# A change to a kernel

A Trainium2 kernel in raw Bass. Each change is traced through the code before it is run; then its result is given, and at the end why.

## The inputs

From the reference program:

~~~python
kernel_name = 'mk_vit_tower_d2_tok_img1024_r4_6803d2'
~~~

The reference program's inputs, by name, type and shape:

~~~text
x: float32 [16, 3, 96, 96]
L0_tok_W: float32 [768, 256]
L0_attn_fwd_Wz: float32 [4, 256, 256]
L0_attn_fwd_bz: float32 [4, 256]
L0_attn_fwd_Wh: float32 [4, 256, 256]
L0_attn_fwd_bh: float32 [4, 256]
L0_attn_bwd_Wz: float32 [4, 256, 256]
L0_attn_bwd_bz: float32 [4, 256]
L0_attn_bwd_Wh: float32 [4, 256, 256]
L0_attn_bwd_bh: float32 [4, 256]
L0_attn_fusion_W: float32 [256, 512]
L0_attn_fusion_b: float32 [256]
L0_attn_ln_gamma: float32 [256]
L0_attn_ln_beta: float32 [256]
L0_ffn_gate_w: float32 [8, 256]
L0_ffn_gate_up_proj: float32 [8, 2048, 256]
L0_ffn_down_proj: float32 [8, 256, 1024]
L1_attn_wq: float32 [8, 256, 64]
L1_attn_wk: float32 [8, 256, 64]
L1_attn_wv: float32 [8, 256, 64]
L1_attn_wo: float32 [8, 64, 256]
L1_attn_w_lr: float32 [256, 2]
L1_attn_w_target: float32 [256, 256]
L1_attn_w_gates: float32 [256, 8]
L1_attn_rms_w: float32 [256]
L1_ffn_ln1_g: float32 [256]
L1_ffn_ln1_b: float32 [256]
L1_ffn_w1: float32 [1024, 256]
L1_ffn_b1: float32 [1024]
L1_ffn_ln2_g: float32 [1024]
L1_ffn_ln2_b: float32 [1024]
L1_ffn_w2: float32 [256, 1024]
L1_ffn_b2: float32 [256]
~~~

## The kernel

This version passes the check below. Parts that the changes do not touch are left out, as marked.

~~~python
from contextlib import ExitStack
import concourse.bass as bass
from concourse import mybir
F32 = mybir.dt.float32
F32R = mybir.dt.float32r
ALU = mybir.AluOpType
ACT = mybir.ActivationFunctionType
AX_X = mybir.AxisListType.X
P = 128
B, S = 16, 36
T = B * S
H = 256
KH = H // P
NT = T // 2
# ... lines 15 to 19 left out
UNITS = 4
STEPS = L * UNITS
E = 8
I = 1024
KI = I // P
HEADS, DH = 8, 64
AT = 2 * S
NAT = T // AT
# ... lines 28 to 40 left out
V_BZ, V_BH, V_GAM, V_BET, V_FB, V_RMS = 0, 16, 32, 34, 36, 38
V_L1G, V_L1B, V_B1, V_GB2, V_B2, V_N = 40, 42, 44, 52, 68, 70
LN_IN = 0
LN_GRU = 2
LN_MOE = 18
LN_ATT = 20
LN_MLP = 22
LN_OUT = 24
LN_ALL = 24
def tower(nc, patches, w_tok, w_gru, w_fus, vecs, w_gate, w_up, w_down, w_qkv, w_gates, w_o, w_1, w_2, slots, mixed, mixed_more, out):
    with ExitStack() as ctx:
        def sb(name, shape, dt=F32):
            return ctx.enter_context(nc.sbuf_tensor(name, shape, dt))
        def sem(name):
            return ctx.enter_context(nc.semaphore(name))
        bank = ctx.enter_context(nc.psum_tensor("bank", [P, 8, 512], F32))
# ... lines 57 to 60 left out
        vec = sb("vec", [P, V_N])
        wr = sb("wr", [P, KH, E])
        wqkv = xp[:].rearrange("p k t -> p (k t)")[:, 0:KH * 3 * HEADS * DH].rearrange("p (k n) -> p k n", k=KH)
        wga = sb("wga", [P, KH, HEADS])
# ... lines 65 to 82 left out
        xn = sb("xn", [P, KH, T])
        zz = [sb(f"zz{i}", [P, KH, NT]) for i in range(2)]
        aa = [sb(f"aa{i}", [P, KH, NT]) for i in range(2)]
        tt = [sb(f"tt{i}", [P, KH, NT]) for i in range(2)]
        gru_y = sb("gru_y", [P, UNITS, KH, NT])
        gru_x = sb("gru_x", [P, UNITS, KH, NT])
        yy = [gru_y[:, i] for i in range(UNITS)]
        xx = [gru_x[:, i] for i in range(UNITS)]
        sq = [sb(f"sq{i}", [P, KH, NT]) for i in range(2)]
# ... lines 92 to 99 left out
        ac = scratch[:, 0:KH * NT]
        ysum = [scratch[:, i * NT:(i + 1) * NT] for i in range(2)]
        s_load = {n: sem("s_load_" + n) for n in
                  ("wg0", "wg1", "wg2", "wg3", "wf", "vec", "wr", "wqkv", "wga", "wo", "w1", "w2")}
# ... lines 104 to 109 left out
        s_cen = sem("s_cen")
# ... lines 111 to 117 left out
        s_bc = sem("s_bc")
        s_norm = sem("s_norm")
        s_aff = sem("s_aff")
# ... lines 121 to 138 left out
        def unit(s):
            return s // UNITS, s % UNITS, s % 2, (s % UNITS) // 2
        def spread_bank(i):
            return 5 + i % 2
        def spreads(i):
            return i + 1 if i < LN_MOE else i - 1
        def mean_bank(i):
            if i == LN_MOE - 1:
                return 3
            if LN_GRU <= i < LN_MOE:
# ... lines 149 to 159 stand in the diff
            return ((4, 7), (2, 3))[m][n]
        def half(n):
            return slice(n * NT, (n + 1) * NT)
        def ln_source(i):
            if LN_GRU <= i < LN_MOE:
                return yy[(i - LN_GRU) % UNITS]
            return h[:, :, half(i % 2)]
        def ln_target(i):
            if LN_GRU <= i < LN_MOE:
# ... lines 169 to 175 stand in the diff
        xg = [x[:].rearrange("p k t -> p (k t)")[:, 0:KH * C].rearrange("p (k t) -> p k t", t=C) for x in tt]
        mx1 = sb("mx1", [TT, 6]); keys = sb("keys", [TT, E, 6]); pr = sb("pr", [TT, E, 6]); prs = sb("prs", [TT, E, 6]); ex = sb("ex", [TT, E, 6])
        sel = sb("sel", [TT, 2, E, 6]); den = sb("den", [TT, 6]); dest = sb("dest", [TT, 2, E, 6])
        msk = sb("msk", [TT, E, 6], mybir.dt.bfloat16); incl = sb("incl", [TT, E, 6], mybir.dt.bfloat16)
        place = sb("place", [TT, 2, 6], mybir.dt.int32)
        before = sb("before", [TT, TT]); not_before = sb("not_before", [TT, TT], mybir.dt.bfloat16)
# ... lines 182 to 199 left out
        zero16 = sb("zero16", [P, NT], mybir.dt.bfloat16)
# ... lines 201 to 208 left out
        s_flag = sem("s_flag"); s_bt = sem("s_bt"); s_add = sem("s_add")
# ... lines 210 to 218 left out
        qt, kt = [x[:].rearrange("p u k t -> p (u k t)").rearrange("p (m t) -> p m t", t=T) for x in (gru_x, gru_y)]
        vt = wdn2[0:AT].rearrange("p i k n -> p (i k n)").rearrange("p (t n) -> p t n", t=NAT)
        ot = wgf[:, 4 * T:8 * T].rearrange("p (m t) -> p m t", t=T)
        gex = sb("gex", [AT, NAT, HEADS])
        sc, pt = [[x[0:AT].rearrange("p k t -> p (k t)").rearrange("p (e t) -> p e t", t=AT) for x in b]
# ... lines 224 to 229 stand in the diff
        s_wo = sem("s_wo"); s_ha = sem("s_ha")
        q1 = arena[:, 0:2048].rearrange("p (k n) -> p k n", k=KH)
        q2 = arena[:, 2048:4096].rearrange("p (k n) -> p k n", k=KI)
        w1 = wup[1][:, 0, :].rearrange("p (k n) -> p k n", k=KH)
        w2 = wup[1][:, 1, :].rearrange("p (k n) -> p k n", k=KI)
# ... lines 235 to 237 left out
        xh, xl = [[arena[:, 4096 + (2 * n + c) * KH * NT:4096 + (2 * n + c + 1) * KH * NT]
                   .rearrange("p (k t) -> p k t", t=NT) for n in range(2)] for c in range(2)]
        gy = [wgf[:, n * KI * NT:(n + 1) * KI * NT].rearrange("p (k t) -> p k t", t=NT) for n in range(2)]
# ... lines 241 to 252 left out
        def _(sp):
            w_rows, x_rows = [x.rearrange("(k p) n -> p k n", p=P) for x in (w_tok, patches)]
            for g, ks in enumerate(FIRST_ROWS):
                sp.dma_start(wt[:, ks, :], w_rows[:, ks, :]).then_inc(s_in[g], 16)
                sp.dma_start(xp[:, ks, half(0)], x_rows[:, ks, half(0)]).then_inc(s_in[g], 16)
            for g in range(2):
                ks = slice(3 * g, 3 * g + 3)
                sp.dma_start(xp[:, ks, half(1)], x_rows[:, ks, half(1)]).then_inc(s_in[len(FIRST_ROWS) + g], 16)
            sp.dma_start(vec[:], vecs).then_inc(s_load["vec"], 16)
            for l in range(L):
                sp.dma_start(wg[:, l], w_gru[l].rearrange("d g (k p) n -> p d g k n", p=P)).then_inc(s_load[f"wg{l}"], 16)
                if l == 0:
                    sp.dma_start(wf[:], w_fus.rearrange("(k p) n -> p k n", p=P)).then_inc(s_load["wf"], 16)
            sp.dma_start(wr[:], w_gate.rearrange("(k p) n -> p k n", p=P)).then_inc(s_load["wr"], 16)
            sp.wait_ge(s_empty, 3)
            for u in range(CT):
                sp.dma_start(slots.rearrange("(g u p) n -> p u g n", u=CT, p=TT)[:, u],
                             empty[:, u:u + 1, :].broadcast_to([TT, E * PASSES, ROW])).then_inc(s_clear, 16)
            for table in sums:
                sp.dma_start(table.rearrange("(g p) n -> p g n", p=TT),
                             empty[:, 0:1, 0:H].broadcast_to([TT, (T + SPARE) // TT, H])).then_inc(s_clear, 16)
# ... lines 274 to 290 left out
            sp.dma_start(wqkv, w_qkv.rearrange("(k p) n -> p k n", p=P)).then_inc(s_load["wqkv"], 16)
            sp.dma_start(wo, w_o.rearrange("(k p) n -> p k n", p=P)).then_inc(s_load["wo"], 16)
            sp.dma_start(wga[:], w_gates.rearrange("(k p) n -> p k n", p=P)).then_inc(s_load["wga"], 16)
# ... lines 294 to 303 left out
            def back_load(c):
                for n in range(2):
                    sp.dma_start(back[:, n * JT:(n + 1) * JT, :],
                                 sums[c][n * NT:(n + 1) * NT, :].rearrange("(j p) n -> p j n", p=TT)).then_inc(s_back[n], 16)
# ... lines 308 to 311 left out
            with sp.If(sp.value_load(flag[0:1, 0:1]) > 0):
                sp.wait_ge(s_add, 2)
# ... lines 314 to 321 left out
            sp.dma_start(w1, w_1.rearrange("(k p) n -> p k n", p=P)).then_inc(s_load["w1"], 16)
            sp.dma_start(w2, w_2.rearrange("(k p) n -> p k n", p=P)).then_inc(s_load["w2"], 16)
# ... lines 324 to 328 left out
        def _(pool):
# ... lines 330 to 342 left out
            pool.affine_select(out=cmask[:], in_=cmask[:], compare_op=ALU.is_gt, fill=0.0, base=0,
                               pattern=[[1, AT]], channel_multiplier=-1).then_inc(s_const, 1)
# ... lines 345 to 353 left out
            def power(i):
                pool.wait_ge(s_ve, i + 1)
                if 2 <= i < LN_MOE or i >= LN_MLP:
                    pool.wait_ge(s_bc, spreads(i - 2))
# ... lines 358 to 361 left out
            def edge(s):
                at = 0 if s % 2 == 0 else S - 1
                pool.wait_ge(s_clip, s + 1)
                pool.memset(ac[:, at::S], 0.0).then_inc(s_edge, 1)
# ... lines 366 to 415 left out
            for k in range(KI):
                pool.tensor_tensor(w2[:, k, :], q2[:, k, :].bitcast(F32),
                                   vec[:, V_GB2 + 2 * k:V_GB2 + 2 * k + 1].broadcast_to([P, H]), ALU.mult).then_inc(s_gam, 1)
            for i in range(LN_MLP, LN_OUT):
                power(i)
            for n in range(2):
                i = LN_OUT + n
                pool.wait_ge(s_st, i - 1)
                to = sq[i % 2][:, 0, :]
                for m in range(1, KI):
# ... lines 426 to 428 left out
                    pool.tensor_tensor(to, gsq[n][:, 0, :] if m == 1 else to, gsq[n][:, m, :], ALU.add)\
# ... lines 430 to 432 left out
        def _(pe):
            def stay_warm(count, b=7, rows=P):
                for _ in range(count):
                    pe.matmul(bank[0:rows, b, 0:NT], zero16[:, 0:rows], zero16[:], start=True, stop=True)
            def ln_mean(i, src):
                for k in range(KH):
                    last = pe.matmul(bank[:, mean_bank(i), 0:NT], avg[:], src[:, k, :], start=(k == 0), stop=(k == KH - 1))
                last.then_inc(s_mean, 1)
            def ln_square(i):
                added = LN_GRU <= i < LN_MOE - 2
                if added:
                    pe.wait_ge(s_pre, i - LN_GRU + 1)
                else:
                    pe.wait_ge(s_sq, i + 1)
                if i >= 1:
                    pe.wait_ge(s_ve, i)
                for j in range(JT):
                    for k in range(1 if added else KH):
                        last = pe.matmul(bank[0:TT, stat_bank(i), j:j + 1], sq[i % 2][:, k, j * TT:(j + 1) * TT], mean_h[:],
                                         start=(k == 0), stop=(added or k == KH - 1))
                last.then_inc(s_st, 1)
# ... lines 454 to 461 left out
            def ln_spread(i):
                pe.wait_ge((s_pow if i < LN_OUT else s_rm), i + 1 if i < LN_OUT else i - LN_OUT + 1)
                if i >= 2 and not LN_ATT <= i < LN_MLP:
                    pe.wait_ge(s_norm, spreads(i - 1 if i > LN_OUT else i - 2))
                for c in range(1 if i < LN_OUT else 2):
                    b = spread_bank(i) if i < LN_OUT else 5 + c
                    for j in range(JT):
                        last = pe.transpose(bank[:, b, j * TT:(j + 1) * TT],
                                            rm[i % 2][:, c * JT + j:c * JT + j + 1].broadcast_to([TT, P]), ident[0:TT, 0:TT])
                last.then_inc(s_bc, 1)
            def shift_bias(m):
                pe.wait_ge(s_load["wf"], 16)
                pe.wait_ge(s_load["vec"], 16)
                for k in range(4):
# ... lines 476 to 494 stand in the diff
                                     xp[:, k, half(n)], start=(k == 0), stop=(k == KF - 1))
                    if k == KF - 1:
                        last.then_inc(s_tok, 1)
            pe.wait_ge(s_const, 1)
            stay_warm(12)
# ... lines 500 to 508 left out
            ln_mean(LN_IN, h[:, :, half(0)])
            embed(1, 1)
            embed(1, 2)
            ln_square(LN_IN)
# ... lines 513 to 515 left out
            ln_spread(LN_IN)
            embed(1, 5)
            def fuse(n, k, rows=range(KH)):
# ... lines 519 to 521 left out
                for m in rows:
                    last = pe.matmul(bank[:, 2 * n + m, 0:NT], wfs[:, k, m * P:(m + 1) * P],
# ... lines 524 to 526 left out
            def products(s, g):
                l, u, d, n = unit(s)
                if g == 0:
                    if l == 0:
                        pe.wait_ge(s_norm, n + 1)
                    else:
                        pe.wait_ge(s_aff, s - UNITS + 1)
                    if u == 0:
                        pe.wait_ge(s_load[f"wg{l}"], 16)
                if s >= 1:
                    pe.wait_ge((s_gz, s_gt)[g], s)
                for m in range(KH):
                    for k in range(KH):
                        src = xn[:, k, half(n)] if l == 0 else xx[u][:, k, :]
                        last = pe.matmul(bank[:, 2 * g + m, 0:NT], wg[:, l, d, g, k, m * P:(m + 1) * P], src,
                                         start=(k == 0), stop=(k == KH - 1))
                last.then_inc((s_zmm, s_hmm)[g], 1)
            for it in range(STEPS):
                products(it, 0)
                if it == 0:
                    pe.wait_ge(s_h0, 2 * KH)
                    ln_mean(LN_IN + 1, h[:, :, half(1)])
                elif it == 1:
                    ln_spread(LN_IN + 1)
                    shift_bias(0)
                elif it >= 3:
                    ln_spread(LN_GRU + it - 3)
                products(it, 1)
                if it == 0:
                    ln_square(LN_IN + 1)
# ... lines 557 to 563 left out
                if it >= 1:
# ... lines 565 to 567 left out
                    else:
                        pe.wait_ge(s_y, s - UNITS + 1)
                    if s >= 1:
                        pe.wait_ge(s_cen, LN_GRU + s)
                    ln_mean(LN_GRU + s, yy[s % UNITS])
            ln_spread(LN_MOE - 3)
            pe.wait_ge(s_norm, LN_MOE - 3)
# ... lines 575 to 577 left out
            pe.wait_ge(s_y, STEPS - UNITS)
# ... lines 579 to 581 left out
            pe.wait_ge(s_norm, LN_MOE - 2)
# ... lines 583 to 589 left out
            pe.wait_ge(s_norm, LN_MOE - 1)
            pe.wait_ge(s_cen, LN_MOE)
            fuse(1, 0)
            fuse(1, 1)
            pe.wait_ge(s_norm, LN_MOE)
            fuse(1, 2)
            fuse(1, 3)
            def logits(n):
                pe.wait_ge(s_cen, LN_MOE + n + 1)
# ... lines 599 to 603 left out
            pe.wait_ge(s_load["wr"], 16)
# ... lines 605 to 733 left out
            def spread_last(m, n):
# ... lines 735 to 739 left out
                for u in range(CT):
                    last = pe.matmul(bank[:, spread_sum_bank(m, n), 0:NT], rows_last[:, u, m * P:(m + 1) * P],
                                     place_last[:, u, half(n)], start=(u == 0), stop=(u == CT - 1))
# ... lines 743 to 752 left out
            with nc.body("pe_more", valid_engines=[mybir.EngineType.PE]):
                pe.wait_ge(s_add, 2)
                experts(1)
                for n in range(2):
                    turn_back(1, n)
# ... lines 758 to 800 stand in the diff
                b = (0, 5)[t % 2]
# ... lines 802 to 808 stand in the diff
                    pe.matmul(bank[0:AT, b + o, 0:4 * AT], identb[:], cmask4[:], start=True, stop=False,
                              skip_group_check=True)
                for e in range(HEADS):
                    r = slice(64 * (e % 2), 64 * (e % 2) + 64)
                    last = pe.matmul(bank[0:AT, b + e % 2, (e // 2) * AT:(e // 2 + 1) * AT],
                                     qt[r, e // 2, t * AT:(t + 1) * AT], kt[r, e // 2, t * AT:(t + 1) * AT],
                                     start=False, stop=True, skip_group_check=True)
                last.then_inc(s_sc, 1)
            def turn(t):
# ... lines 818 to 820 left out
                for e in range(HEADS):
                    last = pe.transpose(bank[0:AT, 2 + e // 4, (e % 4) * AT:(e % 4 + 1) * AT],
                                        sc[t % NSC][:, e, :], ident[0:AT, 0:AT])
                last.then_inc(s_ptp, 1)
            def values(t):
                pe.wait_ge(s_pt, t + 1)
                pe.wait_ge(s_vgc, t + 1)
# ... lines 828 to 834 stand in the diff
                                     vt[:, t, e * DH:(e + 1) * DH], pt[t % 2][:, (e % 2) * 4 + e // 2, :],
                                     start=True, stop=True)
                last.then_inc(s_o, 1)
            def project(n, m):
                if m == 0:
                    pe.wait_ge(s_load["wo"], 16)
                    pe.wait_ge(s_oc, (n + 1) * NAT // 2)
                    pe.wait_ge(s_scf, NAT - 1)
                for k in range(4):
                    last = pe.matmul(bank[:, 2 * n + m, 0:NT], wo[:, k, m * P:(m + 1) * P],
                                     ot[:, k, half(n)], start=(k == 0), stop=(k == 3))
                if m == KH - 1:
                    last.then_inc(s_wo, 1)
            def shift_products(pairs, warm=True):
                pe.wait_ge(s_q2, 1)
                pe.wait_ge(s_ve, LN_MLP + 1)
                for m, k in pairs:
                    if warm:
                        stay_warm(1, 1)
                    for part in (vh, vl):
                        last = pe.matmul(bank[:, 4, 2 * m:2 * m + 2], q2[:, k, m * P:(m + 1) * P],
# ... lines 856 to 862 stand in the diff
            pe.wait_ge(s_abs, 2)
            pe.matmul(bank[:, 7, 0:2], ones[:], asum[:], start=True, stop=True).then_inc(s_absp, 1)
            scores(1)
            tokens(0)
            for t in range(NAT):
                if t < 2:
                    for q in range(8 + 4 * t, 12 + 4 * t):
                        heads(q)
                if t + 2 < NAT:
                    scores(t + 2)
                else:
                    project(0, t + 2 - NAT)
                if t >= 1:
                    values(t - 1)
                if t + 1 < NAT:
# ... lines 878 to 880 left out
            ln_mean(LN_MLP, h[:, :, half(0)])
            values(NAT - 1)
            pairs = [(m, k) for m in range(KH) for k in range(KI)]
            project(1, 0)
            pe.wait_ge(s_oc, NAT)
            ln_square(LN_MLP)
            project(1, 1)
            ln_spread(LN_MLP)
            shift_products(pairs[:2])
            pe.wait_ge(s_ha, 2)
            ln_mean(LN_MLP + 1, h[:, :, half(1)])
            shift_products(pairs[2:5])
            pe.wait_ge(s_cen, LN_MLP + 2)
            shift_products(pairs[5:7])
            ln_square(LN_MLP + 1)
            stay_warm(3, 1)
            def hidden(q):
# ... lines 898 to 902 left out
                for k in range(KH):
                    for part in (xh[n], xl[n]):
                        last = pe.matmul(bank[:, m % 2, 0:NT], q1[:, k, m * P:(m + 1) * P], part[:, k, :],
                                         start=(k == 0 and part is xh[n]), stop=(k == KH - 1 and part is xl[n]))
                last.then_inc(s_u, 1)
            def outward(q):
# ... lines 909 to 912 left out
                if q == 0:
                    pe.wait_ge(s_norm, spreads(LN_MLP + 1))
                if q == KI:
                    pe.wait_ge(s_norm, spreads(LN_OUT))
                for m in range(KH):
                    last = pe.matmul(bank[:, 2 + m, 0:NT], w2[:, k, m * P:(m + 1) * P], gy[n][:, k, :],
# ... lines 919 to 955 left out
        def _(sc_):
            def squares(i):
                sc_.wait_ge(s_cen, i + 1)
                if i >= 2:
                    sc_.wait_ge(s_st, i - 1)
                sc_.activation(sq[i % 2][:], ln_target(i), ACT.Square).then_inc(s_sq, 1)
            def affine(i, gain, shift):
                sc_.wait_ge(s_norm, spreads(i))
                for m in range(KH):
                    if LN_GRU <= i < LN_MOE:
                        src, dst = yy[(i - LN_GRU) % UNITS][:, m, :], xx[(i - LN_GRU) % UNITS][:, m, :]
                    else:
                        src = dst = xn[:, m, half(i % 2)]
                    last = sc_.activation(dst, src, ACT.Identity, scale=vec[:, gain + m:gain + m + 1],
                                          bias=vec[:, shift + m:shift + m + 1] if shift is not None else 0.0)
                last.then_inc(s_aff, 1)
# ... lines 972 to 974 left out
            sc_.wait_ge(s_load["vec"], 16)
            sc_.wait_ge(s_vconst, 7)
            for it in range(STEPS + 1):
                if it < STEPS:
# ... lines 979 to 983 left out
                    for m in range(KH):
                        last = sc_.activation(aa[it % 2][:, m, :], bank[:, m, 0:NT], ACT.Sigmoid, scale=-1.0,
                                              bias=nbz[:, c + m:c + m + 1])
# ... lines 987 to 989 left out
                if it == 2:
                    sc_.wait_ge(s_load["wf"], 16)
                    for k in range(4):
                        sc_.activation(wfs[:, k, :], wf[:, k, :], ACT.Identity,
                                       scale=vec[:, V_GAM + k % 2:V_GAM + k % 2 + 1], bias=0.0).then_inc(s_wfs, 1)
                if 0 <= it - 3 < STEPS - UNITS:
                    affine(LN_GRU + it - 3, V_GAM, V_BET)
                if it < STEPS:
# ... lines 998 to 1000 left out
                    for m in range(KH):
                        last = sc_.activation(tt[it % 2][:, m, :], bank[:, 2 + m, 0:NT], ACT.Tanh,
                                              bias=vec[:, V_BH + c + m:V_BH + c + m + 1])
                    last.then_inc(s_gt, 1)
                if 0 <= it - 1 < STEPS:
                    squares(LN_GRU + it - 1)
            for n in range(2):
                squares(LN_MOE + n)
            sc_.wait_ge(s_max, 1)
            sc_.activation(ex[:], prs[:], ACT.Exp).then_inc(s_exp, 1)
            sc_.wait_ge(s_pow, LN_MOE + 2)
            for j in range(6):
                if j % 2 == 0:
                    sc_.wait_ge(s_xtp, j // 2 + 1)
                last = sc_.activation(xtok[:, j, 0:H], bank[0:TT, j // 2, j % 2 * H:(j % 2 + 1) * H], ACT.Identity,
                                      scale=rmoe[:, j:j + 1], bias=0.0)
# ... lines 1017 to 1019 left out
            def turned(c, x):
# ... lines 1021 to 1023 left out
                sc_.activation(xg[x % 2], bank[:, 6, 0:KH * C].rearrange("p (k t) -> p k t", t=C), ACT.Copy)\
                   .then_inc(ps[c]["xg"], 1)
            def copy_down(c, x):
# ... lines 1027 to 1029 left out
                sc_.activation(down_out[:], bank[:, 7, 0:KH * C].rearrange("p (k t) -> p k t", t=C), ACT.Copy)\
# ... lines 1031 to 1052 left out
                        copy_down(c, x)
                    if x + 1 < RUNS[c]:
                        sigmoids(c, x + 1, range(1, KI))
            def copy_last():
                for m in range(KH):
                    sc_.wait_ge(s_ldown, m + 1)
# ... lines 1059 to 1064 stand in the diff
            ahead = sc_.mark_branch_hint_location()
            experts(0)
            sc_.br_lt(more, 1, on_true="act_on", on_false="act_more").branch_hint(ahead)
            with nc.body("act_more", valid_engines=[mybir.EngineType.Activation]):
                sc_.wait_ge(s_lturn, 2)
                experts(1)
                sc_.br("act_on")
            nc.switch_bb("act_on")
            for n in range(2):
                squares(LN_ATT + n)
            def absolutes(c):
                w = (w1, w2)[c]
# ... lines 1077 to 1086 stand in the diff
                sc_.activation((qt, kt)[c][:, m, half(n)], bank[:, head_bank(q), 0:NT], ACT.Copy,
                               scale=DH ** -0.5 if c == 0 else 1.0).then_inc(s_qkc, 1)
            def keep_gates():
                sc_.wait_ge(s_gates, 1)
                sc_.activation(gex[:].rearrange("p t e -> p (t e)"), bank[0:AT, 4, 0:NAT * HEADS], ACT.Exp,
                               scale=-1.0).then_inc(s_ge, 1)
            def keep_tokens(t):
                sc_.wait_ge(s_vg, t + 1)
                sc_.activation(vt[:, t, :], bank[0:AT, 7, :], ACT.Copy).then_inc(s_vgc, 1)
# ... lines 1096 to 1098 left out
            def keep_turned(t):
                sc_.wait_ge(s_ptp, t + 1)
                if t >= 2:
                    sc_.wait_ge(s_o, t - 1)
                sc_.activation(pt[t % 2][:].rearrange("p (b e) t -> p b (e t)", b=2),
                               bank[0:AT, 2:4, 0:4 * AT], ACT.Copy).then_inc(s_pt, 1)
            def keep_out(t):
                sc_.wait_ge(s_o, t + 1)
# ... lines 1107 to 1114 stand in the diff
            exponents(1)
            for t in range(NAT):
                if t < 2:
                    for q in range(8 + 4 * t, 12 + 4 * t):
                        keep_heads(q)
                if t >= 1:
                    keep_out(t - 1)
                if t + 1 < NAT:
                    keep_tokens(t + 1)
                if t + 2 < NAT:
                    exponents(t + 2)
                keep_turned(t)
            keep_out(NAT - 1)
            squares(LN_MLP)
            sc_.activation(awake[:], mean_h[0:1, :], ACT.Gelu)
            affine(LN_MLP, V_L1G, V_L1B)
            squares(LN_MLP + 1)
            def mean_part(n):
                sc_.wait_ge(s_gb, 1)
                sc_.wait_ge(s_bc, spreads(LN_OUT + n))
                for m in range(KH):
                    last = sc_.activation((zz, tt)[n][1][:, m, :], bank[:, 6, 0:NT], ACT.Identity, scale=gb[:, m, 0:1],
                                          bias=gbn[:, m:m + 1])
                last.then_inc(s_mg, 1)
            for n in range(2):
                for m in range(KI):
# ... lines 1141 to 1144 left out
                    sc_.activation(gy[n][:, m, :], bank[:, m % 2, 0:NT], ACT.Gelu, scale=wsi[:, 0:1],
                                   bias=vec[:, V_B1 + m:V_B1 + m + 1]).then_inc(s_gel, 1)
                    sc_.wait_ge(s_gel, q + 1)
                    sc_.activation(gsq[n][:, m, :], gy[n][:, m, :], ACT.Square).then_inc(s_gsq, 1)
                    if q == 1:
                        affine(LN_MLP + 1, V_L1G, V_L1B)
            mean_part(1)
            for t in range(6):
                sc_.wait_ge(s_tr, t + 1)
                sc_.activation(oc[:, t, :], bank[0:TT, t % 2, 0:H], ACT.Copy).then_inc(s_trc, 1)
        @block.vector
        def _(dve):
# ... lines 1157 to 1161 left out
            def out_var(i):
# ... lines 1163 to 1166 left out
                link(dve, dve.tensor_tensor(msq_[:], stat_[:, 0:3], stat_[:, 0:3], ALU.mult))
                link(dve, dve.tensor_tensor(var_[:], stat_[:, 3:6], msq_[:], ALU.subtract))
                dve.tensor_scalar(ve_[:], var_[:], 0.0, EPS, ALU.max, ALU.add).then_inc(s_ve, 1)
            def out_root(i):
                x = rm[i % 2]
                dve.wait_ge(s_pow, i + 1)
                dve.tensor_tensor(x[:, 3:6], stat[i % 2][:, 0:3], x[:, 0:3], ALU.mult).then_inc(s_rm, 1)
            def wide(b):
                return bank[:, b:b + 1, 0:NT].broadcast_to([P, KH, NT])
            def ln_center(i):
                dve.wait_ge(s_mean, i + 1)
                dve.tensor_tensor(ln_target(i), ln_source(i), wide(mean_bank(i)), ALU.subtract).then_inc(s_cen, 1)
            def ln_eps(i):
                e2 = {LN_ATT: RMS_EPS, LN_MLP: EPS}.get(i - i % 2)
                gain, shift = (1.0, EPS) if e2 is None else (1.0 + e2, e2 * EPS)
                dve.wait_ge(s_st, i + 1)
                if i >= 2:
                    dve.wait_ge(s_pow, i - 1)
# ... lines 1185 to 1198 stand in the diff
            dve.memset(tile_reset[:], 1.0).then_inc(s_v, 1)
            chain[0] += 1
            dve.wait_ge(s_v, chain[0])
            dve.memset(tile_reset[:, :, 0:1], 0.0)
            dve.tensor_copy(identb[:], ident[0:AT, 0:AT])
            dve.tensor_copy(cmask4[:].rearrange("p (e t) -> p e t", e=4),
                            cmask[:].rearrange("p (o t) -> p o t", o=1).broadcast_to([AT, 4, AT])).then_inc(s_vconst, 1)
            def take_tokens(n):
                for m in range(KH):
                    dve.wait_ge(s_tok, 2 * n + m + 1)
                    dve.tensor_copy(h[:, m, half(n)], bank[:, 2 * n + m, 0:NT]).then_inc(s_h0, 1)
            take_tokens(0)
            ln_center(LN_IN)
            ln_eps(LN_IN)
            ln_norm(LN_IN)
            dve.wait_ge(s_load["vec"], 16)
            dve.tensor_scalar(nbz[:], vec[:, V_BZ:V_BZ + 16], -1.0, None, ALU.mult).then_inc(s_vconst, 1)
            take_tokens(1)
            ln_center(LN_IN + 1)
            def candidate(s):
# ... lines 1219 to 1221 left out
                dve.scalar_tensor_tensor(out=zz[s % 2][:], in0=aa[s % 2][:], scalar=1.0, in1=tt[s % 2][:], op0=ALU.subtract,
                                         op1=ALU.mult).then_inc(s_nb, 1)
            def recur(s):
                b, y = zz[s % 2], yy[s % UNITS]
                dve.wait_ge(s_nb, s + 1)
                dve.wait_ge(s_edge, s + 1)
                to = y if s < UNITS else b
                rev = slice(None) if s % 2 == 0 else slice(None, None, -1)
                dve.tensor_tensor_scan(both(to)[:, rev], ac[:, rev], both(b)[:, rev], 0.0,
                                       ALU.mult, ALU.subtract).then_inc(s_scan, 1)
            def residual(s):
                if s >= UNITS:
                    dve.wait_ge(s_scan, s + 1)
                    dve.wait_ge(s_aff, s - 3)
                    dve.tensor_tensor(yy[s % UNITS][:], zz[s % 2][:], xx[s % UNITS], ALU.add).then_inc(s_y, 1)
            def clip(s):
# ... lines 1238 to 1240 left out
                dve.tensor_scalar(ac, both(aa[s % 2]), 1e-8, 1.0, ALU.max, ALU.min).then_inc(s_clip, 1)
            for it in range(STEPS):
# ... lines 1243 to 1245 left out
                if it == 1:
                    ln_norm(LN_IN + 1)
                if it >= 3:
                    ln_norm(LN_GRU + it - 3)
# ... lines 1250 to 1252 left out
                if it == 2:
                    dve.wait_ge(s_wb, KH)
                    dve.tensor_tensor(fbias[:], bank[:, 4, 0:KH], vec[:, V_FB:V_FB + KH], ALU.add).then_inc(s_fb, 1)
                if it == 0:
                    ln_eps(LN_IN + 1)
                if it >= 2:
                    ln_eps(LN_GRU + it - 2)
# ... lines 1260 to 1303 left out
            dve.wait_ge(s_pow, LN_MOE + 2)
            dve.tensor_tensor(prs[:], pr[:], over(rmoe), ALU.mult).then_inc(s_max, 1)
# ... lines 1306 to 1308 left out
            dve.tensor_tensor_scan(incl[:].rearrange("p e j -> p (e j)"), tile_reset[:].rearrange("p e j -> p (e j)"),
                                   msk[:].rearrange("p e j -> p (e j)"), 0.0, ALU.mult, ALU.add).then_inc(s_msk, 1)
# ... lines 1311 to 1314 left out
            dve.tensor_tensor(xtok[:, :, H + 1:ROW], by_tile(ex[:]),
                              den[:].rearrange("p (j o) -> p j o", o=1).broadcast_to([TT, 6, E]), ALU.mult).then_inc(s_comb, 1)
# ... lines 1317 to 1330 left out
            def activate(c, x, chunks=range(KI)):
# ... lines 1332 to 1334 left out
                for m in chunks:
                    dve.wait_ge(ps[c]["sig"], x * KI + m + 1)
                    dve.tensor_tensor(gt[m % 2], bank[:, 2 + m % 4, 0:C], sg[m % 2], ALU.mult).then_inc(s_vact[c], 1)
                    dve.wait_ge(s_vact[c], x * KI + m + 1)
                    dve.tensor_tensor(act[i][:, m, :], bank[:, 2 + m % 4, 256:256 + C], gt[m % 2],
                                      ALU.mult).then_inc(ps[c]["act"], 1)
            def weigh(c, x):
# ... lines 1342 to 1348 left out
                for u in range(CT):
                    last = dve.tensor_scalar(yw[i][:, u, :], bank[0:TT, 0, u * H:(u + 1) * H],
                                             xs[x % NX][:, u, H + 1 + x % E:H + 2 + x % E], None, ALU.mult)
# ... lines 1352 to 1363 left out
            def places():
# ... lines 1365 to 1367 left out
                for u in range(CT):
                    dve.tensor_scalar(place_last[:, u, :], token_row, xl_rows[:, u, H:H + 1],
                                      xl_rows[:, u, H + 1 + LAST:H + 2 + LAST], ALU.is_equal, ALU.mult).then_inc(s_put, 1)
# ... lines 1371 to 1374 left out
            def add_back(c, n, done):
                dve.wait_ge(s_bt, 2 * c + n + 1)
                for m in range(KH):
                    last = dve.tensor_tensor(h[:, m, half(n)], bank[:, sum_bank(m, n), 0:NT], h[:, m, half(n)], ALU.add)
                last.then_inc(done, 1)
            def add_spread(m, n):
                dve.wait_ge(s_spread, 2 * m + n + 1)
                return dve.tensor_tensor(h[:, m, half(n)], bank[:, spread_sum_bank(m, n), 0:NT], h[:, m, half(n)], ALU.add)
# ... lines 1383 to 1393 left out
            for n in range(2):
                add_spread(1, n).then_inc(s_add, 1)
            dve.br_lt(more, 1, on_true="dve_on", on_false="dve_more").branch_hint(ahead)
            with nc.body("dve_more", valid_engines=[mybir.EngineType.DVE]):
                for i in range(2):
                    dve.wait_ge(s_mix[0][i], 16 * CT * MIXED[0][i])
                experts(1)
                dve.wait_ge(s_add, 2)
                for n in range(2):
                    add_back(1, n, s_more)
# ... lines 1404 to 1410 stand in the diff
                dve.wait_ge(s_absp, 2)
                link(dve, dve.reciprocal(ws[:], wsi[:]))
                link(dve, dve.reciprocal(wsi[:], ws[:]))
            def ternary(c):
                w, q = ((w1, q1), (w2, q2))[c]
                flat = w.rearrange("p k n -> p (k n)")
                dve.tensor_scalar(qtmp[:, 0, :], flat, ws[:, c:c + 1], -0.5, ALU.mult, ALU.is_lt).then_inc(s_v, 1)
                dve.tensor_scalar(qtmp[:, 1, :], flat, ws[:, c:c + 1], 0.5, ALU.mult, ALU.is_gt).then_inc(s_v, 1)
# ... lines 1419 to 1421 left out
            def split_shift():
                gbv = vec[:, V_GB2:V_GB2 + 16].rearrange("p (k c) -> p k c", c=2)
                link(dve, dve.tensor_copy(vh[:], gbv))
                dve.tensor_tensor(vl[:], gbv, vh[:].bitcast(F32), ALU.subtract).then_inc(s_q2, 1)
            def product_shift():
                dve.wait_ge(s_gbp, 1)
                link(dve, dve.tensor_scalar(gb[:], bank[:, 4, 0:4].rearrange("p (m c) -> p m c", c=2),
                                            wsi[:, 1:2], None, ALU.mult))
                for m in range(KH):
                    link(dve, dve.tensor_tensor(gb[:, m, 1:2], gb[:, m, 1:2], vec[:, V_B2 + m:V_B2 + m + 1], ALU.add))
                dve.tensor_scalar(gbn[:], gb[:, :, 1], -1.0, None, ALU.mult).then_inc(s_gb, 1)
            def softmax_in(t):
# ... lines 1434 to 1437 left out
                s4 = bank[0:AT, b:b + 2, 0:4 * AT].rearrange("p b (e t) -> p b e t", e=4)
                link(dve, dve.tensor_reduce(rmax[t % 2][:].rearrange("p (b e) -> p b e", b=2), s4, AX_X, ALU.max))
                dve.tensor_tensor(x.rearrange("p (b e) t -> p b e t", b=2), s4,
                                  rmax[t % 2][:].rearrange("p (b e o) -> p b e o", b=2, o=1).broadcast_to([AT, 2, 4, AT]),
                                  ALU.subtract).then_inc(s_scf, 1)
            def softmax_out(t):
# ... lines 1444 to 1447 left out
                link(dve, dve.scalar_tensor_tensor(out=rden[:], in0=gex[:, t, :], scalar=1.0, in1=rsum[:],
                                                   op0=ALU.add, op1=ALU.mult))
                link(dve, dve.reciprocal(rden[:], rden[:]))
                dve.tensor_tensor(x[:], x[:], rden[:].rearrange("p (e o) -> p e o", o=1).broadcast_to([AT, HEADS, AT]),
                                  ALU.mult).then_inc(s_pn, 1)
            ternary_scale()
            softmax_in(0)
            for t in range(NAT):
                if t + 1 < NAT:
# ... lines 1457 to 1462 left out
            def add_attention(n):
                dve.wait_ge(s_wo, n + 1)
                dve.tensor_tensor(h[:, :, half(n)], bank[:, 2 * n:2 * n + 2, 0:NT], h[:, :, half(n)],
                                  ALU.add).then_inc(s_ha, 1)
            def split_rows(n):
                dve.wait_ge(s_aff, affine_count(LN_MLP + n))
                link(dve, dve.tensor_copy(xh[n], xn[:, :, half(n)]))
                dve.tensor_tensor(xl[n], xn[:, :, half(n)], xh[n].bitcast(F32), ALU.subtract).then_inc(s_xs, 1)
            add_attention(0)
            ln_center(LN_MLP)
# ... lines 1473 to 1480 left out
            def sum_hidden(q):
# ... lines 1482 to 1484 left out
                to, i = ysum[n], LN_OUT + n
# ... lines 1486 to 1490 left out
                dve.tensor_tensor(to, gy[n][:, 0, :] if k == 1 else to, gy[n][:, k, :], ALU.add).then_inc(s_accy, 1)
            def take_product(n):
                dve.wait_ge(s_w2, n + 1)
                dve.wait_ge(s_bc, spreads(LN_OUT + n))
                tmp, root = zz[0] if n == 0 else tt[0], aa[n]
                link(dve, dve.tensor_copy(root[:, 0, :], bank[:, 5, 0:NT]))
                dve.scalar_tensor_tensor(out=tmp[:], in0=bank[:, 2:4, 0:NT], scalar=wsi[:, 1:2],
                                         in1=root[:, 0:1, :].broadcast_to([P, KH, NT]), op0=ALU.mult,
                                         op1=ALU.mult).then_inc(s_norm, 1)
            def close(n):
                tmp, tmp2 = (zz, tt)[n]
                dve.wait_ge(s_norm, spreads(LN_OUT + n))
                dve.wait_ge(s_mg, n + 1)
                link(dve, dve.tensor_tensor(tmp[:], tmp[:], tmp2[:], ALU.subtract))
                dve.tensor_tensor(h[:, :, half(n)], h[:, :, half(n)], tmp[:], ALU.add).then_inc(s_fin, 1)
# ... lines 1506 to 1519 left out
def kernel(**inputs):
# ... lines 1521 to 1529 left out
    bias = [np.stack([a["L0_attn_fwd_b" + g], a["L0_attn_bwd_b" + g]], 1) for g in "zh"]
# ... lines 1531 to 1552 left out
~~~

## The check

Each version is built for the chip and then run in the instruction-level simulator with its race detector on. The run must end, and the outputs must be finite and agree with the reference within bounds. A version can fail by a data race, a semaphore race, a deadlock, NaN or inf, wrong values, a read of memory that it has not written, or a refusal by the build. The simulator fills memory that was never written with NaN and refuses most reads of bytes that still belong to an earlier tile.

## Change 1, to the kernel above

~~~diff
--- before.py
+++ after.py
@@ -149,11 +149,13 @@
                 return 7
             return 6 + i % 2
         def stat_bank(i):
+            if i == LN_ATT:
+                return 1
             if LN_GRU <= i < LN_MOE or i % 2 == 0 or i >= LN_OUT:
                 return 4
             return 6
         def head_bank(q):
-            return (2, 3, 4, 7)[q % 4] if q < 8 else (4, 7)[q % 2]
+            return (2, 3, 4, 7, 0)[q % 5] if q < 8 else (4, 7)[q % 2]
         def sum_bank(m, n):
             return (2, 5)[n] + m
         def spread_sum_bank(m, n):
@@ -169,7 +171,7 @@
                 return yy[(i - LN_GRU) % UNITS]
             return xn[:, :, half(i % 2)]
         def affine_count(i):
-            return max(0, min(i + 1, LN_MOE - UNITS) - LN_GRU) + max(0, i + 1 - LN_ATT)
+            return max(0, min(i + 1, LN_MOE - UNITS) - LN_GRU) + max(0, i + 1 - LN_MLP)
         wgf = wg[:].rearrange("p l d g k n -> p (l d g k n)")
         act = [x[:].rearrange("p u k t -> p (u k t)")[:, 0:KI * C].rearrange("p (k t) -> p k t", t=C)
                for x in (gru_x, gru_y)]
@@ -224,6 +226,9 @@
                   for b in (zz + tt[:1], aa)]
         NSC = len(sc)
         rmax = [sb(f"rmax{i}", [AT, HEADS]) for i in range(2)]; rsum = sb("rsum", [AT, HEADS]); rden = sb("rden", [AT, HEADS])
+        root_row = ac[:, 0:NT]
+        xa = tt[1]
+        s_wsc = sem("s_wsc"); s_root = sem("s_root"); s_qkd = sem("s_qkd")
         s_qk = sem("s_qk"); s_qkc = sem("s_qkc"); s_vg = sem("s_vg"); s_gates = sem("s_gates"); s_vgc = sem("s_vgc"); s_ge = sem("s_ge")
         s_sc = sem("s_sc"); s_scf = sem("s_scf"); s_ex = sem("s_ex"); s_pn = sem("s_pn")
         s_ptp = sem("s_ptp"); s_pt = sem("s_pt"); s_o = sem("s_o"); s_oc = sem("s_oc")
@@ -476,19 +481,6 @@
                     last = pe.matmul(bank[:, 4, m:m + 1], wf[:, k, m * P:(m + 1) * P], vec[:, V_BET + k % 2:V_BET + k % 2 + 1],
                                      start=(k == 0), stop=(k == 3))
                 last.then_inc(s_wb, 1)
-            def ln_pair(i, ready, step=1):
-                for n in range(2):
-                    pe.wait_ge(ready, (n + 1) * step)
-                    ln_mean(i + n, h[:, :, half(n)])
-                stay_warm(8, 4)
-                ln_square(i)
-                stay_warm(4, 5)
-                pe.wait_ge(s_cen, i + 2)
-                ln_square(i + 1)
-                stay_warm(5, 5)
-                ln_spread(i)
-                ln_spread(i + 1)
-                stay_warm(10, 4)
             def embed(n, k):
                 for m in range(KH):
                     last = pe.matmul(bank[:, 2 * n + m, 0:NT], wt[:, k, m * P:(m + 1) * P],
@@ -758,43 +750,48 @@
                 pe.wait_ge(s_more, 2)
                 pe.br("pe_on")
             nc.switch_bb("pe_on")
-            ln_pair(LN_ATT, s_add)
-            pe.wait_ge(s_load["wqkv"], 16)
-            pe.wait_ge(s_load["wga"], 16)
             def heads(q):
                 n, c, m = q // 8, q % 8 // 4, q % 4
-                if q % 8 == 0:
-                    pe.wait_ge(s_aff, affine_count(LN_ATT + n))
-                if q == 2:
+                if q == 0:
+                    pe.wait_ge(s_wsc, 2 * KH)
+                    pe.wait_ge(s_cen, LN_ATT + 1)
+                if q == 3:
+                    pe.wait_ge(s_cen, LN_ATT + 2)
+                if 5 <= q < 8:
+                    pe.wait_ge(s_qkd, q - 4)
+                if q == 8:
                     pe.wait_ge(s_norm, spreads(LN_ATT + 1))
-                if q == 8:
                     pe.wait_ge(s_ge, 1)
                 if q in (9, 13):
                     pe.wait_ge(s_vgc, (q - 1) // 4 - 1)
-                if q >= 8:
-                    pe.wait_ge(s_qkc, q - 1)
-                elif q >= 4:
-                    pe.wait_ge(s_qkc, q - 3)
+                if q >= 10:
+                    pe.wait_ge(s_qkc, q - 9)
                 for k in range(KH):
                     last = pe.matmul(bank[:, head_bank(q), 0:NT], wqkv[:, k, c * 512 + m * P:c * 512 + (m + 1) * P],
                                      xn[:, k, half(n)], start=(k == 0), stop=(k == KH - 1))
                 last.then_inc(s_qk, 1)
+            def rows_of(t, k):
+                return xa[:, k, t * AT:(t + 1) * AT] if t < NAT // 2 else xn[:, k, t * AT:(t + 1) * AT]
             def tokens(t):
-                pe.wait_ge(s_qkc, (8, 12)[t] if t < 2 else 16)
+                if t == 0:
+                    pe.wait_ge(s_qkd, 8)
+                    pe.wait_ge(s_norm, spreads(LN_ATT))
+                else:
+                    pe.wait_ge(s_qkc, 4 if t == 1 else 8)
                 if t >= 1:
                     pe.wait_ge(s_vgc, t)
                 else:
                     pe.wait_ge(s_absp, 2)
                 for k in range(KH):
-                    last = pe.matmul(bank[0:AT, 7, :], xn[:, k, t * AT:(t + 1) * AT], wqkv[:, k, 1024:1536],
+                    last = pe.matmul(bank[0:AT, 7, :], rows_of(t, k), wqkv[:, k, 1024:1536],
                                      start=(k == 0), stop=(k == KH - 1))
                 last.then_inc(s_vg, 1)
             def gates():
-                pe.wait_ge(s_aff, affine_count(LN_ATT + 1))
-                pe.wait_ge(s_qkc, 7)
+                pe.wait_ge(s_norm, spreads(LN_ATT + 1))
+                pe.wait_ge(s_qkd, 8)
                 for t in range(NAT):
                     for k in range(KH):
-                        last = pe.matmul(bank[0:AT, 4, t * HEADS:(t + 1) * HEADS], xn[:, k, t * AT:(t + 1) * AT], wga[:, k, :],
+                        last = pe.matmul(bank[0:AT, 4, t * HEADS:(t + 1) * HEADS], rows_of(t, k), wga[:, k, :],
                                          start=(k == 0), stop=(k == KH - 1))
                 last.then_inc(s_gates, 1)
             def scores(t):
@@ -802,7 +799,7 @@
                 if t >= 2:
                     pe.wait_ge(s_scf, t - 1)
                 if t == 0 or t == NAT // 2:
-                    pe.wait_ge(s_qkc, 8 if t == 0 else 16)
+                    pe.wait_ge(s_qkd if t == 0 else s_qkc, 8)
                 if t == 1:
                     pe.wait_ge(s_norm, spreads(LN_ATT + 1))
                 for o in range(2):
@@ -828,7 +825,7 @@
                 if t >= 1:
                     pe.wait_ge(s_oc, t)
                 else:
-                    pe.wait_ge(s_qkc, 16)
+                    pe.wait_ge(s_qkc, 8)
                 for e in range(HEADS):
                     r = slice(64 * (e % 2), 64 * (e % 2) + 64)
                     last = pe.matmul(bank[r, 4, (e // 2) * AT:(e // 2 + 1) * AT],
@@ -856,7 +853,20 @@
                                          part[:, k, :], start=(k == 0 and part is vh), stop=(k == KI - 1 and part is vl))
                     if m == KH - 1 and k == KI - 1:
                         last.then_inc(s_gbp, 1)
-            for q in range(8):
+            for n in range(2):
+                pe.wait_ge(s_add, n + 1)
+                ln_mean(LN_ATT + n, h[:, :, half(n)])
+            stay_warm(2, 4)
+            heads(0)
+            ln_square(LN_ATT)
+            heads(1)
+            ln_spread(LN_ATT)
+            heads(2)
+            ln_square(LN_ATT + 1)
+            heads(3)
+            heads(4)
+            ln_spread(LN_ATT + 1)
+            for q in range(5, 8):
                 heads(q)
             gates()
             scores(0)
@@ -1059,6 +1069,12 @@
                     if m == 0:
                         sc_.wait_ge(ps[0]["yp"], LAST)
                     sc_.activation(down_out[:, m, :], bank[:, (7, 1)[m], 0:C], ACT.Copy).then_inc(s_lcopy, 1)
+            sc_.wait_ge(s_load["wqkv"], 16)
+            sc_.wait_ge(s_load["wga"], 16)
+            for k in range(KH):
+                for w in (wqkv, wga):
+                    sc_.activation(w[:, k, :], w[:, k, :], ACT.Identity, scale=vec[:, V_RMS + k:V_RMS + k + 1],
+                                   bias=0.0).then_inc(s_wsc, 1)
             turned(0, 0)
             sc_.wait_ge(s_flag, 1)
             more = sc_.value_load(flag[0:1, 0:1], min_val=0, max_val=1)
@@ -1077,10 +1093,10 @@
                 sc_.wait_ge(s_load[("w1", "w2")[c]], 16)
                 sc_.activation(qtmp[:, c, :], w.rearrange("p k n -> p (k n)"), ACT.Abs,
                                accum_out=asum[:, c:c + 1]).then_inc(s_abs, 1)
-            absolutes(0)
-            for n in range(2):
-                affine(LN_ATT + n, V_RMS, None)
-            absolutes(1)
+            sc_.wait_ge(s_bc, spreads(LN_ATT))
+            sc_.activation(root_row, bank[:, spread_bank(LN_ATT), 0:NT], ACT.Copy).then_inc(s_root, 1)
+            for c in range(2):
+                absolutes(c)
             def keep_heads(q):
                 n, c, m = q // 8, q % 8 // 4, q % 4
                 sc_.wait_ge(s_qk, q + 1)
@@ -1107,8 +1123,6 @@
                 sc_.activation(ot[:, :, t * AT:(t + 1) * AT],
                                bank[:, 4, 0:4 * AT].rearrange("p (e t) -> p e t", e=4),
                                ACT.Copy).then_inc(s_oc, 1)
-            for q in range(8):
-                keep_heads(q)
             keep_gates()
             exponents(0)
             keep_tokens(0)
@@ -1185,14 +1199,12 @@
                 dve.tensor_scalar(ve[i % 2][:], bank[0:TT, stat_bank(i), 0:3], gain, shift, ALU.mult, ALU.add).then_inc(s_ve, 1)
             def ln_norm(i):
                 dve.wait_ge(s_bc, spreads(i))
+                if i == LN_ATT:
+                    dve.wait_ge(s_root, 1)
+                    dve.tensor_tensor(xa[:], ln_target(i), root_row.rearrange("p (o t) -> p o t", o=1).broadcast_to([P, KH, NT]),
+                                      ALU.mult).then_inc(s_norm, 1)
+                    return
                 dve.tensor_tensor(ln_target(i), ln_target(i), wide(spread_bank(i)), ALU.mult).then_inc(s_norm, 1)
-            def ln_pair(i):
-                for n in range(2):
-                    ln_center(i + n)
-                for n in range(2):
-                    ln_eps(i + n)
-                for n in range(2):
-                    ln_norm(i + n)
             dve.wait_ge(s_const, 11)
             dve.memset(ones16[:], 1.0)
             dve.tensor_scalar(not_before[:], before[:], -1.0, None, ALU.add)
@@ -1404,7 +1416,25 @@
                 dve.wait_ge(s_more, 2)
                 dve.br("dve_on")
             nc.switch_bb("dve_on")
-            ln_pair(LN_ATT)
+            def keep_heads(q):
+                c, m = q // 4, q % 4
+                dve.wait_ge(s_qk, q + 1)
+                dve.wait_ge(s_root, 1)
+                dve.scalar_tensor_tensor(out=(qt, kt)[c][:, m, half(0)], in0=bank[:, head_bank(q), 0:NT],
+                                         scalar=DH ** -0.5 if c == 0 else 1.0, in1=root_row, op0=ALU.mult,
+                                         op1=ALU.mult).then_inc(s_qkd, 1)
+            for n in range(2):
+                ln_center(LN_ATT + n)
+            ln_eps(LN_ATT)
+            ln_norm(LN_ATT)
+            for q in range(3):
+                keep_heads(q)
+            ln_eps(LN_ATT + 1)
+            for q in range(3, 5):
+                keep_heads(q)
+            ln_norm(LN_ATT + 1)
+            for q in range(5, 8):
+                keep_heads(q)
             def ternary_scale():
                 dve.wait_ge(s_absp, 1)
                 dve.tensor_scalar(wsi[:], bank[:, 7, 0:2], 1.0 / (H * I), 1e-5, ALU.mult, ALU.max).then_inc(s_absp, 1)
~~~

### Trace

1. The hunks in order.
   - `stat_bank(20)` becomes 1, and `head_bank` for q<8 cycles 2,3,4,7,0.
   - `affine_count` now counts from LN_MLP.
   - New names: `root_row = ac[:, 0:NT]`, `xa = tt[1]`, and semaphores `s_wsc`, `s_root`, `s_qkd`.
   - PE: `ln_pair` is removed. `heads`, `tokens`, `gates`, `scores` and `values` get new waits, and `rows_of` is added. Heads 0-4 are interleaved with the statistics (banks 0-7).
   - ACT: `wqkv` and `wga` are scaled in place by V_RMS. The spread in bank 5 is copied to `root_row`. The two LN_ATT affines and `keep_heads(0..7)` are removed.
   - DVE: `ln_norm(20)` writes `xa`, `ln_pair` goes, and a new `keep_heads` evacuates q=0..7.

2. Algebra. Previously half 0 was centred, multiplied by the root, then by the gain. Now all columns of `wqkv` and `wga` carry the gain, since the slice is `w[:, k, :]`. Heads 0-7 read centred `xn`, and the root is a per-token factor on the free axis, so `in1=root_row` restores it. Query scaling `DH ** -0.5` is kept for c=0. NAT = 576/72 = 8, so `rows_of` takes `xa` for t=0..3 (columns 0..287) and normalised `xn` for t=4..7. Heads 8-15 read half 1 after `s_norm` 20. Every consumer gets root and gain exactly once.

3. Weight scaling. Two k by two tensors give four increments, and `heads(0)` waits `2 * KH` = 4. ACT first waits for both loads. Could that wait close a cycle? SP issues wqkv, wo and wga with no wait printed between them, but the SP lines before them (274 to 290) are left out. The new wait now stands before `turned(0, 0)`. Whether an omitted SP wait depends on later ACT work cannot be read. The loads precede `back_load` and w1/w2 in the SP program. No cycle is shown.

4. Affine counts. Steps 3..14 give 12 GRU affines. `affine_count(22)` = (14-2)+1 = 13 and `affine_count(23)` = 14. The ACT list now has 12, then LN_MLP, then LN_MLP+1. The removed pair and the removed two counts match.

5. Norm counts. `spreads(20)`=19 and `spreads(21)`=20. Both norms still increment `s_norm` once, the first through the early return. ACT's `s_bc` 19 is spread 20, the nineteenth.

6. Can the interleaving stall?
   - PE: means 20 and 21, then head 0 (`s_cen` 21). DVE centres both first.
   - `ln_square(20)` needs `s_sq` 21, and ACT's squares follow the centres. Head 1 follows.
   - `ln_spread(20)` needs `s_pow` 21. Pool needs `s_ve` 21, and DVE's `ln_eps(20)` comes before any head.
   - ACT finishes squares 20 and 21, then waits `s_bc` 19 and raises `s_root`. `ln_norm(20)` passes.
   - DVE heads 0..2 need `s_qk` 3, and PE issues head 2 without a new wait. `ln_square(21)` needs `s_sq` 22 and `s_ve` 21, both available.
   - DVE `ln_eps(21)` then runs, and PE heads 3 and 4 give `s_qk` 5. `ln_spread(21)` needs `s_pow` 22, which follows `ln_eps(21)`. Pool's extra wait in `power` excludes i=20,21.
   - DVE `ln_norm(21)` gets `s_bc` 20. Heads 5..7 need `s_qkd` 1..3, already produced. No cycle.

7. Banks in the front part.
   - The means use 6 and 7. Head 3 takes 7 after `s_cen` 22. Statistics 20 take 1; `ln_eps(20)` reads it before `s_pow` 21. Statistics 21 take 6, after `s_sq` 22, which implies mean 20 was consumed; spread 21 reuses 6 after `s_pow` 22.
   - Heads 0,1,2 take 2,3,4. Their last readers were `add_spread` on 4,7 then 2,3. PE waits `s_add` 2. DVE is strict FIFO and the increments are on the last two adds. The optional path ends with `s_more` 2 on PE.
   - Could head 4 in bank 0 or statistics in bank 1 meet an old reader? Bank 0 was read by `weigh` and last by `keep_last`, and bank 1 by `copy_last`, all ahead of `s_add` on the main path. Some of those waits are left out, but the data chain requires them.
   - Head 5 reuses 2 after `s_qkd` 1, head 6 reuses 3 after 2, head 7 reuses 4 after 3. These match the evacuations of q=0,1,2.

8. Banks in the second part.
   - `gates` writes 4 after `s_qkd` 8. `scores(0)` writes 0 and 1 after `s_qkd` 8. The abs matmul in bank 7 follows `gates`, so head 3 is already read. `tokens(0)` waits `s_absp` 2.
   - `scores(1)` writes 5 and 6 after `s_norm` 20. DVE's `ln_norm(20)` waited `s_root`, so ACT's read of 5 has finished too.
   - Head 8 uses 4 after `s_ge` 1. Head 9 uses 7 after `s_vgc` (9-1)//4-1 = 1. Head 10 waits `s_qkc` 1 (head 8 in 4), head 11 waits 2 (head 9 in 7). `tokens(1)` waits 4.
   - Head 12 waits 3, which is head 10, the previous user of 4. Head 13 waits `s_vgc` 2, so `tokens(1)` has left 7. Head 14 waits 5 and head 15 waits 6, the right predecessors. `tokens(2)`, `values(0)` and `scores(4)` wait 8, the full new total of `s_qkc`.
   - `turn(0)` in 2 and 3 comes after `s_qkd` 8, which covers heads 5 and 6. All PSUM collisions named by the Trainium skill's PSUM page (two engines, same bank and quadrant) are ordered here.

9. Does the ACT/DVE/PE loop still turn? ACT runs `keep_gates`, `exponents(0)`, `keep_tokens(0)`, `exponents(1)`, `keep_heads(8..11)`. `exponents(0)` depends on softmax_in(0). That comes after ternary_scale, which needs the PE abs matmul and so ACT's two `absolutes`, already issued. PE head 9 then needs `keep_tokens(0)`, ahead of ACT's first head evacuation. Consistent.

10. Buffer `xa`. The softmax buffers are `zz + tt[:1]` and `aa`, so `tt[1]` is outside both. Its earlier use is `xg[1]`, whose PE reads precede the sums DVE waited for. `mean_part` and `close` write or read `tt[1]` for n=1 long after tokens(7). `gates` waits `s_norm` 20, and `tokens(0)` waits 19. No conflict.

11. Buffer `root_row`. It is the first NT columns of `scratch`. The printed aliases are `ac` (GRU only) and `ysum` (the sums for LN_OUT). Is `qtmp`, written by `absolutes` right after the copy, in `scratch`? The definitions of both are left out, so this cannot be decided. No printed line joins them. DVE reads the row only after `s_root` 1.

12. Overwrites of `xn` and `qt`. Half 0 stays centred while heads 0-7, squares(20) and `ln_norm(20)` read it. The next writer is `ln_center(22)`, after attention. Half 1 is normalised in place after `s_bc` 20, which implies its squares were consumed. DVE writes `half(0)` of `qt`/`kt` and ACT writes `half(1)`, disjoint. `scores(0..3)` read columns below 288.

13. Operands. `scalar_tensor_tensor` has one PSUM input and one SBUF input with an SBUF output, all from partition 0. This is within the PSUM page's limit of one PSUM tensor input for VectorE. The `ln_norm` broadcast has [P, KH, NT] on every side. ACT may read PSUM for the root copy. No new SBUF is allocated, and three semaphores are added; the total cannot be formed.

14. Weighing. Nothing printed fails. The riskiest new access is DVE's read of `root_row` and banks 2,3,4,7,0, closed by `dve.wait_ge(s_root, 1)`, `s_qk` q+1 and PE's `s_qkd` waits. What remains open is the early ACT wait for the weight loads and the unseen layout of `scratch`. The forecast is a pass.

Verdict before the run: it passes the check (chance of passing: 82 in 100).

### Result

The version passed the check. It also gave the right result on a Trainium2 chip.

## Why change 1 passed

A near version failed with a data race:

~~~text
PsumBankConflict: PSUM bank conflict (core 0): Activation READ(bank) and the earlier DVE READ(bank) both use PSUM bank 5, partitions 0-31, and nothing orders them: the earlier instruction is DVE instruction #334 and engine Activation is only synchronized with DVE instructions through #333.
Prior Instruction I-6356 : DVE TensorTensor wait:S[s_bc]>=19 out=[dt.float32@tt1_set:[[576, 128], [1, 576]]] in=[dt.float32@xn_set:[[1152, 128], [576, 2], [1, 288]], dt.float32@bank_set+2560:[[4096, 128], [0, 2], [1, 288]]] op=AluOpType.mult  update:S[s_norm]++1
[cut]
~~~

From that version to this one:

~~~diff
--- before.py
+++ after.py
@@ -482,17 +482,4 @@
                                      start=(k == 0), stop=(k == 3))
                 last.then_inc(s_wb, 1)
-            def ln_pair(i, ready, step=1):
-                for n in range(2):
-                    pe.wait_ge(ready, (n + 1) * step)
-                    ln_mean(i + n, h[:, :, half(n)])
-                stay_warm(8, 4)
-                ln_square(i)
-                stay_warm(4, 5)
-                pe.wait_ge(s_cen, i + 2)
-                ln_square(i + 1)
-                stay_warm(5, 5)
-                ln_spread(i)
-                ln_spread(i + 1)
-                stay_warm(10, 4)
             def embed(n, k):
                 for m in range(KH):
@@ -1213,6 +1200,10 @@
             def ln_norm(i):
                 dve.wait_ge(s_bc, spreads(i))
-                to = xa[:] if i == LN_ATT else ln_target(i)
-                dve.tensor_tensor(to, ln_target(i), wide(spread_bank(i)), ALU.mult).then_inc(s_norm, 1)
+                if i == LN_ATT:
+                    dve.wait_ge(s_root, 1)
+                    dve.tensor_tensor(xa[:], ln_target(i), root_row.rearrange("p (o t) -> p o t", o=1).broadcast_to([P, KH, NT]),
+                                      ALU.mult).then_inc(s_norm, 1)
+                    return
+                dve.tensor_tensor(ln_target(i), ln_target(i), wide(spread_bank(i)), ALU.mult).then_inc(s_norm, 1)
             dve.wait_ge(s_const, 11)
             dve.memset(ones16[:], 1.0)
~~~

The weak point is PSUM bank 5. `spread_bank(LN_ATT)` is 5, and ACT copies that bank to `root_row` after `s_bc` 19. DVE's norm of the same half starts on the same `s_bc` 19. Here `ln_norm(LN_ATT)` takes `root_row` from SBUF and first does `dve.wait_ge(s_root, 1)`, so ACT is the only reader of the spread in bank 5. The PE reuse is covered too: `scores(1)` waits `s_norm` 20, which DVE reaches only after `s_root` 1.

The near version multiplied by `wide(spread_bank(i))`. Its message shows that DVE instruction I-6356, waiting `s_bc` 19, writing `tt1` and reading `bank_set+2560`, which is 5 × 512. The conflicting ACT instruction is not printed; it is likely the `root_row` copy. Two readers released by one PE increment had no order between them. The deciding rule is that two engines may not be in one bank and quadrant together, reads against reads included. The message applies it, and the Trainium skill's PSUM page measured ScalarE-read with VectorE-read raising the error on 20 of 20 executes. The near version on a chip: not run.

The trace in hindsight. The forecast was right. Step 8 came nearest to deciding it: it used the `s_root` wait to show ACT had left bank 5 before `scores(1)`. No step ever weighed ACT and DVE both reading spread 20, and step 14 named `root_row` and banks 2, 3, 4, 7, 0 as riskiest, without bank 5. The recounts hold: four `s_wsc` increments, 12 GRU affines, `spreads(20)` = 19, `s_qkc` total 8. Steps 3, 7 and 11 rested partly on left-out lines. The pass settles the early ACT weight wait in step 3 and, for the simulator's run, the `scratch` and `qtmp` doubt in step 11. The chip run gave the right result.

To carry over. When a change adds an ACT copy of a PSUM bank that DVE also reads after the same PE semaphore, check for an order between the two reads, or have DVE read the SBUF copy after waiting for it.
